# A change to a kernel

A Trainium2 kernel in raw Bass. Each change is traced through the code before it is run; then its result is given, and at the end why.

## The inputs

From the reference program:

~~~python
kernel_name = 'mk_prb_d1_jaxref_r8_709e4a'
_drawn_inputs = setup_inputs
def setup_inputs(seed: int=0):
    np.random.seed(seed)
    _w = jnp.asarray
    def _L0_attn_setup():
        import jax, jax.numpy as jnp
        import numpy as np
        B, S, D = (4, 256, 256)
        H, HD = (16, 128)
        key = jax.random.key(seed)
        ks = jax.random.split(key, 5)
        sd = 1.0 / np.sqrt(D)
        return {'hidden_states': jax.random.normal(ks[0], (B, S, D), dtype=jnp.float32), 'Wq': jax.random.uniform(ks[1], (D, H * HD), jnp.float32, -sd, sd), 'Wk': jax.random.uniform(ks[2], (D, H * HD), jnp.float32, -sd, sd), 'Wv': jax.random.uniform(ks[3], (D, H * HD), jnp.float32, -sd, sd), 'Wo': jax.random.uniform(ks[4], (H * HD, D), jnp.float32, -sd, sd)}
    _L0_attn_in = _L0_attn_setup()
    def _L0_ffn_setup():
        import jax, jax.numpy as jnp
        import numpy as np
        HID = 256
        INTER = 1024
        NEXP = 8
        TOPK = 2
        EPS = 1e-05
        def _mock_fused_moe(x, selected_experts, routing_weights, expert_weight):
            y = jnp.einsum('bsh,hd->bsd', x, expert_weight)
            scale = routing_weights.sum(axis=-1, keepdims=True)
            return y * scale
        key = jax.random.key(seed)
        ks = jax.random.split(key, 6)
        s = lambda fan_in: 1.0 / np.sqrt(fan_in)
        return {'hidden_states': jax.random.normal(ks[0], (4, 512, HID), dtype=jnp.float32), 'gate_w': jax.random.uniform(ks[1], (HID, NEXP), jnp.float32, -s(HID), s(HID)), 'up_w': jax.random.uniform(ks[2], (HID, INTER), jnp.float32, -s(HID), s(HID)), 'down_w': jax.random.uniform(ks[3], (INTER, HID), jnp.float32, -s(INTER), s(INTER)), 'expert_weight': jax.random.normal(ks[4], (HID, HID), dtype=jnp.float32), 'ln_gamma': jnp.ones((HID,), jnp.float32), 'ln_beta': jnp.zeros((HID,), jnp.float32)}
    _L0_ffn_in = _L0_ffn_setup()
    _d = {'L0_attn_hidden_states': _L0_attn_in['hidden_states'], 'L0_attn_Wq': _L0_attn_in['Wq'], 'L0_attn_Wk': _L0_attn_in['Wk'], 'L0_attn_Wv': _L0_attn_in['Wv'], 'L0_attn_Wo': _L0_attn_in['Wo'], 'L0_ffn_gate_w': _L0_ffn_in['gate_w'], 'L0_ffn_up_w': _L0_ffn_in['up_w'], 'L0_ffn_down_w': _L0_ffn_in['down_w'], 'L0_ffn_expert_weight': _L0_ffn_in['expert_weight'], 'L0_ffn_ln_gamma': _L0_ffn_in['ln_gamma'], 'L0_ffn_ln_beta': _L0_ffn_in['ln_beta']}
    _x0 = _d['L0_attn_hidden_states']
    _d['L0_attn_hidden_states'] = jax.random.normal(jax.random.fold_in(jax.random.key(seed), 1), (4, 1024, 256), dtype=_x0.dtype)
    del _x0
    return _d
def setup_inputs(seed=0):
    import zlib
    import numpy as np
    out = dict(_drawn_inputs(seed))
    spreads = {'L0_ffn_ln_gamma': (1.0, 0.2), 'L0_ffn_ln_beta': (0.0, 0.1)}
    factors = {}
    for name, (base, spread) in spreads.items():
        noise = np.random.default_rng([zlib.crc32(name.encode()), seed]).standard_normal(out[name].shape)
        drawn = base * np.exp(spread * noise) if base else spread * noise
        out[name] = jnp.asarray(drawn.astype(out[name].dtype))
    for name, factor in factors.items():
        out[name] = (out[name] * factor).astype(out[name].dtype)
    return out
~~~

## The kernel

This version passes the check below. Parts that the changes do not touch are left out, as marked.

~~~python
from contextlib import ExitStack
import concourse.bass as bass
from concourse import mybir
F32 = mybir.dt.float32
F32R = mybir.dt.float32r
BF16 = mybir.dt.bfloat16
I32 = mybir.dt.int32
ALU = mybir.AluOpType
ACT = mybir.ActivationFunctionType
AX = mybir.AxisListType
P = 128
EPS = 1e-5
MASKED = -1e30
RSQRT_GUESS = float(0x5F3759DF)
NEWTON = 3
TILES = 16
SLOTS = 24
UNITS = 12
HALVES = 4
WO_UNITS = 8
PARTS = 4
SLOT_BEGIN = [0, 4, 12, 16, 24]
PART_QK0, PART_QK1, PART_V, PART_O = range(4)
PROJ_BANK, SPARE0, SPARE1, TURN0, TURN1 = range(5)
SPARES = (SPARE0, SPARE1)
def step_order(last):
    scores = {0: [4, 5], 1: [6], 2: [7], 4: [8], 5: [9], 6: [10], 8: [11],
              12: [12, 13], 13: [14], 14: [15], 16: [16], 17: [17], 18: [18], 19: [19]}
    weights = {0: PART_QK0, 3: PART_O, 6: PART_QK1, 9: PART_V}
    units = {3: [("proj", 0, PROJ_BANK), ("proj", 1, SPARE0)], 4: [("proj", 2, SPARE1)],
             7: [("wo", 0, PROJ_BANK)], 9: [("wo", 1, SPARE0)], 10: [("proj", 3, SPARE1)],
             13: [("wo", 2, PROJ_BANK)], 14: [("proj", 4, PROJ_BANK)],
             15: [("proj", 5, SPARE0), ("wo", 3, PROJ_BANK)], 16: [("proj", 6, SPARE1)],
             18: [("wo", 4, PROJ_BANK)], 20: [("wo", 5, SPARE0)],
             21: [("proj", 7, SPARE1)], 22: [("proj", 8, PROJ_BANK)], 23: [("proj", 9, SPARE1)]}
    if last:
        norms = {s: [("stats", i, None)] for i, s in enumerate((5, 7, 8, 12))}
        norms |= {16: [("normed", 0, None)], 17: [("normed", 1, None)], 18: [("xturn", 0, SPARE1)], 19: [("xturn", 1, SPARE0)]}
        moved = {13: [], 14: [], 15: [("wo", 2, PROJ_BANK), ("wo", 3, SPARE0)]}
        units = {s: moved.get(s, units.get(s, [])) + norms.get(s, []) for s in range(SLOTS)}
    order = [("turn", 0, None)]
    for s in range(SLOTS):
        first, end = s in SLOT_BEGIN, s + 1 in SLOT_BEGIN
        now = [q for q in scores.get(s, []) if not (last and q >= TILES)]
        order += [("scores", q, None) for q in now]
        order += [u for u in units.get(s, []) if not (last and u[0] == "proj")]
        if first:
            order += [("exp", q, None) for q in now[:1]]
            order.append(("turn", s + 1, None))
# ... lines 50 to 55 left out
        order.append(("pv", s, None))
        if end:
            order.append(("out", SLOT_BEGIN.index(s + 1) - 1, None))
    if not last:
        return order + [("proj", 10, SPARE0), ("proj", 11, PROJ_BANK), ("wo", 6, SPARE1), ("wo", 7, TURN1)]
    return order + [("xturn", 2, SPARE1), ("xturn", 3, PROJ_BANK), ("wo", 6, SPARE0), ("wo", 7, TURN0)]
FIRST_ORDER = [("proj", 0), ("proj", 1), ("stats", 2), ("proj", 2), ("stats", 3), ("proj", 3),
               ("scores", 0), ("exp", 0), ("proj", 4), ("scores", 1), ("exp", 1), ("proj", 5),
               ("scores", 2), ("exp", 2), ("proj", 6), ("scores", 3), ("exp", 3), ("proj", 7),
               ("proj", 8), ("normed", 1), ("proj", 9), ("proj", 10), ("proj", 11)]
def layer_kernel(nc, x, wq, wk, wv, wo, gate_w, up_w, down_w, expert_w, gamma, beta, out):
    B, S, D = x.shape
    HEADS_D = wq.shape[1]
    INTER = up_w.shape[1]
    EXPERTS = gate_w.shape[1]
    KT = D // P
    NT = S // P
    CH = 512
    NC = S // CH
    TPC = CH // P
    IT = INTER // P
    PAIRS = HEADS_D // (2 * P)
    SCALE = float(P) ** -0.5
    GW = D + EXPERTS
    assert (D, S, KT, NT, NC, IT) == (256, 1024, 2, 8, 2, 8)
    x_v = x.rearrange("b (t p) d -> b p t d", p=P)
# ... lines 82 to 86 left out
    with ExitStack() as ctx:
        def sb(name, shape, dt=F32):
            return ctx.enter_context(nc.sbuf_tensor(name, shape, dt))
        def bank(name, n=1):
            return ctx.enter_context(nc.psum_tensor(name, [P, 512 * n], F32))
        def sem(name):
            return ctx.enter_context(nc.semaphore(name))
        xT_hi, xT_lo = (sb(f"xT_{h}", [P, KT, S], F32R) for h in ("hi", "lo"))
# ... lines 95 to 101 left out
        hid_hi = [shared[:, 8192 * c:8192 * c + 4096].rearrange("p (i s) -> p i s", i=IT) for c in range(NC)]
        hid_lo = [shared[:, 8192 * c + 4096:8192 * c + 8192].rearrange("p (i s) -> p i s", i=IT) for c in range(NC)]
        prob = [sb("prob0", [P, TPC, CH]), sb("prob1", [P, TPC, S])]
        xn = prob[0][:, :, :].rearrange("p r (a d) -> p (r a) d", a=2)
        hid = prob[1][:, :, :].rearrange("p r (a s) -> p (r a) s", a=2)
        pT_hi, pT_lo = (sb(f"pT_{h}", [P, 3, CH], F32R) for h in ("hi", "lo"))
        pD_hi, pD_lo = (sb(f"pD_{h}", [P, 2 * P], F32R) for h in ("hi", "lo"))
        w_raw = sb("w_raw", [P, PARTS, 512])
        w_hi, w_lo = (sb(f"w_{h}", [P, PARTS, 512], F32R) for h in ("hi", "lo"))
        up_hi, up_lo = (sb(f"up_{h}", [P, KT, INTER], F32R) for h in ("hi", "lo"))
        down_hi, down_lo = (sb(f"down_{h}", [P, IT, D], F32R) for h in ("hi", "lo"))
        eg_hi, eg_lo = (sb(f"eg_{h}", [P, KT, GW], F32R) for h in ("hi", "lo"))
        up_raw = prob[1][:, 0:2, :]
        down_raw = prob[1][:, 2:4, :].rearrange("p r (a n) -> p (r a) n", n=D)
        acc = sb("acc", [P, NT, D])
        eg_raw = acc[:, :, :].rearrange("p t d -> p (t d)")[:, 0:KT * GW].rearrange("p (k n) -> p k n", k=KT)
        xin = sb("xin", [P, NT, D])
        y = sb("y", [P, NT, D])
        gamma_b, beta_b = sb("gamma_b", [P, D]), sb("beta_b", [P, D])
        ident = sb("ident", [P, P])
        ident_bf, mask_bf = sb("ident_bf", [P, P], BF16), sb("mask_bf", [P, P], BF16)
        stats = sb("stats", [P, NT, 6])
        mean, var, rstd, tmp, half = (sb(n, [P, NT]) for n in ("mean", "var", "rstd", "tmp", "half"))
        halves, three_halves = sb("halves", [P, NT]), sb("three_halves", [P, NT])
        mean_x, rstd_x = sb("mean_x", [P, NT]), sb("rstd_x", [P, NT])
        top8 = sb("top8", [P, NT, 8])
        top2 = sb("top2", [P, NT])
# ... lines 129 to 131 left out
        ps_out, ps_proj = bank("ps_out"), bank("ps_proj")
        banks = [ps_scores[0][:, 0:512], ps_scores[0][:, 512:1024], ps_scores[1][:, 0:512],
                 ps_scores[1][:, 512:1024], ps_turn[0][:, :], ps_turn[1][:, :], ps_out[:, :], ps_proj[:, :]]
        unit_banks = [banks[7], banks[1], banks[3], banks[4], banks[5]]
        s_const = sem("constants_made")
        s_fraw = sem("ffn_weights_loaded")
        s_fhi, s_flo = sem("ffn_weights_hi"), sem("ffn_weights_lo")
        s_xin = sem("x_loaded")
        s_raw = [sem(f"weights_loaded{p}") for p in range(PARTS)]
        s_whi, s_wlo = ([sem(f"weights_{h}{p}") for p in range(PARTS)] for h in ("hi", "lo"))
        s_dve = sem("vector_chain")
        s_xn, s_xt, s_xthi, s_xtlo = sem("xn_made"), sem("xT_made"), sem("xT_hi_made"), sem("xT_lo_made")
        s_up, s_relu, s_hid, s_hhi, s_hlo = sem("up_done"), sem("relu_made"), sem("hid_made"), sem("hid_hi_made"), sem("hid_lo_made")
        s_dn, s_y, s_yn = sem("down_done"), sem("y_made"), sem("y_normed")
        s_stats, s_moments = sem("statistics_made"), sem("moments_made")
        s_pool, s_fin = sem("pool_chain"), sem("ffn_added")
        s_proj, s_projhi, s_projlo = sem("proj_done"), sem("proj_hi_made"), sem("proj_lo_made")
        s_sc, s_max, s_exp, s_rcp = (sem(n) for n in ("scores_done", "max_made", "exp_made", "rcp_made"))
        s_pt, s_pthi, s_ptlo, s_pv = sem("turned"), sem("pT_hi_made"), sem("pT_lo_made"), sem("pv_done")
        s_othi, s_otlo = sem("oT_hi_made"), sem("oT_lo_made")
        s_wo, s_acc, s_out = sem("wo_done"), sem("acc_added"), sem("acc_loaded_or_stored")
        MOMENTS = 4 + 4 * NEWTON
        CHAIN = 2 * NT
        POOL_CHAIN = 3 * MOMENTS + 2 * NT
        def tile_of(q):
            h = q // 4
            return h, h % 2, (h // 2) % 2, q % 4, 4 * (h % 2) + q % 4
# ... lines 159 to 169 left out
        def wo_tiles(i):
            t = 4 * (i // 2 % 2) + 2 * (i % 2)
            return t, t + 1
# ... lines 173 to 178 left out
        @block.sync
        def _(sp):
            sp.dma_start(xin[:, :, :], x_v[0]).then_inc(s_xin, 16)
            sp.dma_start(up_raw, up_w.rearrange("(k p) n -> p k n", p=P)).then_inc(s_fraw, 16)
            sp.dma_start(down_raw, down_w.rearrange("(k p) n -> p k n", p=P)).then_inc(s_fraw, 16)
            sp.dma_start(eg_raw[:, :, 0:D], expert_w.rearrange("(k p) n -> p k n", p=P)).then_inc(s_out, 16)
            with nc.allow_non_contiguous_dma(reason="rows of 8 gate weights"):
                sp.dma_start(eg_raw[:, :, D:GW], gate_w.rearrange("(k p) n -> p k n", p=P)).then_inc(s_out, 16)
            sp.dma_start(gamma_b[:, :], gamma.rearrange("(a d) -> a d", a=1).broadcast_to([P, D])).then_inc(s_fraw, 16)
            sp.dma_start(beta_b[:, :], beta.rearrange("(a d) -> a d", a=1).broadcast_to([P, D])).then_inc(s_fraw, 16)
            with sp.Fori(0, B) as b:
                with sp.Fori(0, PAIRS) as g:
                    n = b * PAIRS + g
                    for h, part in ((0, PART_QK0), (1, PART_QK1)):
                        raw = w_raw[:, part, :].rearrange("p (m k c) -> p m k c", m=2, k=KT)
                        sp.wait_ge(s_wlo[part], n + 1)
                        sp.dma_start(raw[:, 0], wq_v[g, h]).then_inc(s_raw[part], 16)
                        sp.dma_start(raw[:, 1], wk_v[g, h]).then_inc(s_raw[part], 16)
                    sp.wait_ge(s_wlo[PART_V], n + 1)
                    sp.dma_start(w_raw[:, PART_V, :].rearrange("p (k c) -> p k c", k=KT), wv_v[g]).then_inc(s_raw[PART_V], 16)
                    sp.wait_ge(s_wlo[PART_O], n + 1)
                    sp.dma_start(w_raw[:, PART_O, :].rearrange("p (s c) -> p s c", s=2), wo_v[g]).then_inc(s_raw[PART_O], 16)
                sp.wait_ge(s_fin, b * NT + NT)
                sp.dma_start(xin[:, :, :], x_v[(b + 1) % B]).then_inc(s_xin, 16)
        @block.gpsimd
        def _(pool):
            for part in range(PARTS):
# ... lines 206 to 217 left out
            def split_lo(n, part):
                pool.wait_ge(s_whi[part], n + 1)
                pool.tensor_tensor(w_lo[:, part, :], w_raw[:, part, :], w_hi[:, part, :], ALU.subtract).then_inc(s_wlo[part], 1)
            before, done = 3 + MOMENTS, [3]
            def link(b, ins):
                done[0] += 1
                ins.then_inc(s_pool, 1)
                pool.wait_ge(s_pool, done[0] if b is None else b * POOL_CHAIN + before + done[0])
            def moments(b, lo, k, mean, rstd):
                ts = slice(lo, lo + k)
                st = stats[:, ts, :]
                link(b, pool.tensor_tensor(tmp[:, ts], st[:, :, 1], st[:, :, 4], ALU.subtract))
# ... lines 230 to 244 left out
                        link(b, ins)
                ins.then_inc(s_moments, 1)
            pool.wait_ge(s_stats, 1)
            moments(None, 0, NT, mean_x, rstd_x)
            pool.wait_ge(s_fraw, 64)
            with pool.Fori(0, B) as b:
                for part in (PART_QK0, PART_QK1, PART_V):
                    split_lo(b * PAIRS, part)
                done[0] = 0
                for t in range(NT):
                    if t % TPC == 0:
                        pool.wait_ge(s_stats, b * 3 + 2 + t // TPC)
                        moments(b, t, TPC, mean, rstd)
                    pool.wait_ge(s_yn, b * NT + t + 1)
                    link(b, pool.tensor_tensor(y[:, t, :], y[:, t, :], gamma_b[:, :], ALU.mult))
                    link(b, pool.tensor_tensor(y[:, t, :], y[:, t, :], beta_b[:, :], ALU.add))
                    if t == 0:
                        pool.wait_ge(s_out, b * 16 + 32)
                        pool.wait_ge(s_flo, 3)
                    pool.tensor_tensor(acc[:, t, :], y[:, t, :], xin[:, t, :], ALU.add).then_inc(s_fin, 1)
                with pool.Fori(0, PAIRS - 1) as g:
                    n = b * PAIRS + g
                    split_lo(n + 1, PART_QK0)
                    split_lo(n, PART_O)
                    split_lo(n + 1, PART_QK1)
                    split_lo(n + 1, PART_V)
                split_lo(b * PAIRS + PAIRS - 1, PART_O)
                pool.wait_ge(s_stats, b * 3 + 4)
                moments(b, 0, NT, mean_x, rstd_x)
                assert done[0] == POOL_CHAIN
        @block.tensor
        def _(pe):
            def three(ps, w_parts, m_parts, first, final):
                for i, (a, c) in enumerate(((0, 1), (1, 0), (0, 0))):
                    mm = pe.matmul(ps, w_parts[a], m_parts[c], start=first and i == 0, stop=final and i == 2)
                return mm
            def xT(k, lo, n):
                return xT_hi[:, k, lo:lo + n], xT_lo[:, k, lo:lo + n]
# ... lines 283 to 305 left out
                pe.matmul(ps[:, qs], ident_bf[:, :], mask_bf[:, :], start=False, stop=True).then_inc(s_sc, 1)
            def step(b, n, last):
                free = {PROJ_BANK: (s_projlo, n * UNITS + UNITS), SPARE0: (s_projlo, n * UNITS + UNITS - 1), SPARE1: (s_acc, n * WO_UNITS + 1),
                        TURN0: (s_ptlo, n * SLOTS + SLOTS - 1), TURN1: (s_ptlo, n * SLOTS + SLOTS)}
                for kind, i, where in step_order(last):
                    if kind == "scores":
                        if i == 8:
# ... lines 313 to 364 left out
                        pe.wait_ge(*free[where])
                        x_transposed(unit_banks[where], b + 1, i)
                        free[where] = (s_xtlo, b * 4 + 4 + i + 1)
            def x_transposed(ps, b, g):
                pe.wait_ge(s_xn, b * NT + TPC * (g // 2 + 1))
                for r in range(TPC):
                    mm = pe.transpose(ps[:, r * P:(r + 1) * P], xn[:, TPC * (g // 2) + r, (g % 2) * P:(g % 2 + 1) * P], ident[:, :])
                mm.then_inc(s_xt, 1)
            pe.wait_ge(s_const, 2)
            for g in range(4):
                x_transposed(banks[4 + g], 0, g)
            with pe.Fori(0, B) as b:
                n0 = b * PAIRS
                pe.wait_ge(s_acc, n0 * WO_UNITS + 1)
                pe.wait_ge(s_flo, 1)
                for e in range(NC * IT):
                    c, i = e // IT, e % IT
                    if i == 0:
                        pe.wait_ge(s_xtlo, b * 4 + 2 * (c + 1))
                    if e >= 4:
                        pe.wait_ge(s_relu, b * 16 + e - 3)
                    for k in range(KT):
                        w = slice(i * P, (i + 1) * P)
                        mm = three(banks[e % 4], (up_hi[:, k, w], up_lo[:, k, w]), xT(k, c * CH, CH), k == 0, k == KT - 1)
                    mm.then_inc(s_up, 1)
                for t in range(NT):
                    c = t // TPC
                    toks = slice((t % TPC) * P, (t % TPC + 1) * P)
                    if t == 0:
                        pe.wait_ge(s_relu, b * 16 + 16)
                        pe.wait_ge(s_flo, 3)
                    if t >= 2:
                        pe.wait_ge(s_y, b * NT + t - 1)
                    for k in range(KT):
                        three(banks[2 + t % 2][:, 0:GW], xT(k, t * P, P), (eg_hi[:, k, :], eg_lo[:, k, :]), k == 0, k == KT - 1)
                    if t % TPC == 0:
                        pe.wait_ge(s_hlo, b * 16 + 8 * (c + 1))
                    for i in range(IT):
                        mm = three(banks[t % 2][:, 0:D], (hid_hi[c][:, i, toks], hid_lo[c][:, i, toks]),
                                   (down_hi[:, i, :], down_lo[:, i, :]), i == 0, i == IT - 1)
                    mm.then_inc(s_dn, 1)
                for kind, i in FIRST_ORDER:
# ... lines 407 to 423 left out
        def _(act):
            def hi(dst, src, scale=1.0):
                return act.activation(dst, src, ACT.Copy, scale=scale)
            def weights_hi(n, part):
                act.wait_ge(s_raw[part], n * (32 if part <= PART_QK1 else 16) + (32 if part <= PART_QK1 else 16))
                hi(w_hi[:, part, :], w_raw[:, part, :]).then_inc(s_whi[part], 1)
# ... lines 430 to 439 left out
            def step(b, n, last):
                for kind, i, where in step_order(last):
                    if kind == "exp":
                        exp(n, i)
                    elif kind == "turn":
                        dst, _, at = turned(i)
                        act.wait_ge(s_pt, n * SLOTS + i + 1)
                        hi(dst, ps_turn[i % 2][:, at:CH]).then_inc(s_pthi, 1)
                    elif kind == "out":
                        act.wait_ge(s_pv, n * SLOTS + SLOT_BEGIN[i + 1])
                        hi(oT_hi[:, i // 2, (i % 2) * CH:(i % 2 + 1) * CH], ps_out[:, :]).then_inc(s_othi, 1)
                    elif kind == "weights":
                        if i == PART_O:
                            act.wait_ge(s_acc, n * WO_UNITS + 1)
                        weights_hi(n if i == PART_O else n + 1, i)
                    elif kind == "proj":
                        proj_hi(unit_banks[where], n + 1, i)
                    elif kind == "xturn":
                        x_hi(unit_banks[where], b + 1, i)
            def x_hi(ps, b, g):
                act.wait_ge(s_xt, b * 4 + g + 1)
                hi(xT_hi[:, g % 2, (g // 2) * CH:(g // 2 + 1) * CH], ps).then_inc(s_xthi, 1)
            act.wait_ge(s_fraw, 64)
            act.wait_ge(s_out, 32)
            hi(up_hi[:, :, :], up_raw).then_inc(s_fhi, 1)
            hi(down_hi[:, :, :], down_raw).then_inc(s_fhi, 1)
            hi(eg_hi[:, :, :], eg_raw).then_inc(s_fhi, 1)
            for g in range(4):
                x_hi(banks[4 + g], 0, g)
            act.wait_ge(s_flo, 3)
            with act.Fori(0, B) as b:
                n0 = b * PAIRS
                for part in (PART_QK0, PART_QK1, PART_V):
                    weights_hi(n0, part)
                def hidden_hi(e):
                    act.wait_ge(s_hid, b * 16 + e + 1)
                    hi(hid_hi[e // IT][:, e % IT, :], hid[:, e % IT, :]).then_inc(s_hhi, 1)
# ... lines 477 to 480 left out
                    act.activation(hid[:, e % IT, :], banks[e % 4], ACT.Relu).then_inc(s_relu, 1)
                    if e > 0:
                        hidden_hi(e - 1)
                hidden_hi(NC * IT - 1)
                for kind, i in FIRST_ORDER:
                    if kind == "exp":
                        exp(n0, i)
# ... lines 488 to 496 left out
        def _(dve):
# ... lines 498 to 510 left out
            def step(b, n, last):
                for kind, i, where in step_order(last):
# ... lines 513 to 532 left out
                            last_add = dve.scalar_tensor_tensor(out=acc[:, t, :], in0=unit_banks[where][:, a * D:(a + 1) * D],
                                                                scalar=prob_rcp[:, q:q + 1], in1=acc[:, t, :], op0=ALU.mult, op1=ALU.add)
                        last_add.then_inc(s_acc, 1)
                    elif kind == "stats":
                        if i == 0:
                            dve.wait_ge(s_xin, b * 16 + 32)
                        ins = statistics(xin, 2 * i)
                        if i == NT // 2 - 1:
                            ins.then_inc(s_stats, 1)
                    elif kind == "normed":
                        if i == 0:
                            dve.wait_ge(s_moments, b * 3 + 4)
                        normed(i)
                    elif kind == "xturn":
                        x_lo(unit_banks[where], b + 1, i)
            dve.memset(ps_out[:, 0:1], 0.0).then_inc(s_otlo, 1)
            dve.memset(ps_proj[:, 0:1], 0.0).then_inc(s_acc, 1)
            dve.memset(pD_hi[:, 0:P].bitcast(F32), 0.0).then_inc(s_dve, 1)
            dve.memset(pD_lo[:, 0:P].bitcast(F32), 0.0).then_inc(s_dve, 1)
            before, done = 2, [2]
            def link(b, ins):
                done[0] += 1
                ins.then_inc(s_dve, 1)
                dve.wait_ge(s_dve, done[0] if b is None else b * CHAIN + before + done[0])
            def statistics(src, t):
                dve.bn_stats(stats[:, t, :], src[:, t, :])
                return dve.bn_stats(stats[:, t + 1, :], src[:, t + 1, :])
            def normed(half_of_tiles):
                for t in range(TPC * half_of_tiles, TPC * (half_of_tiles + 1)):
                    dve.tensor_scalar(xn[:, t, :], xin[:, t, :], mean_x[:, t:t + 1], rstd_x[:, t:t + 1],
                                      ALU.subtract, ALU.mult).then_inc(s_xn, 1)
            def x_lo(ps, b, g):
                dst = slice((g // 2) * CH, (g // 2 + 1) * CH)
                dve.wait_ge(s_xthi, b * 4 + g + 1)
                dve.tensor_tensor(xT_lo[:, g % 2, dst], ps, xT_hi[:, g % 2, dst], ALU.subtract).then_inc(s_xtlo, 1)
            dve.wait_ge(s_xin, 16)
            for i in range(NT // 2):
                last = statistics(xin, 2 * i)
            last.then_inc(s_stats, 1)
            for i, (raw, h_, l_) in enumerate(((up_raw, up_hi, up_lo), (down_raw, down_hi, down_lo), (eg_raw, eg_hi, eg_lo))):
                dve.wait_ge(s_fhi, i + 1)
                dve.tensor_tensor(l_[:, :, :], raw, h_[:, :, :], ALU.subtract).then_inc(s_flo, 1)
            dve.wait_ge(s_moments, 1)
            normed(0)
            normed(1)
            for g in range(4):
                x_lo(banks[4 + g], 0, g)
            with dve.Fori(0, B) as b:
                n0 = b * PAIRS
                done[0] = 0
                def feed_forward_sum(t):
                    dve.wait_ge(s_dn, b * NT + t + 1)
                    dve.tensor_copy(y[:, t, :], banks[t % 2][:, 0:D])
                    link(b, dve.max(top8[:, t, :], banks[2 + t % 2][:, D:GW]))
                    link(b, dve.tensor_tensor(top2[:, t:t + 1], top8[:, t, 0:1], top8[:, t, 1:2], ALU.add))
                    dve.scalar_tensor_tensor(out=y[:, t, :], in0=banks[2 + t % 2][:, 0:D], scalar=top2[:, t:t + 1], in1=y[:, t, :],
                                             op0=ALU.mult, op1=ALU.add).then_inc(s_y, 1)
                def normed_y(c):
                    dve.wait_ge(s_moments, b * 3 + 2 + c)
                    for t in range(TPC * c, TPC * (c + 1)):
                        dve.tensor_scalar(y[:, t, :], y[:, t, :], mean[:, t:t + 1], rstd[:, t:t + 1],
                                          ALU.subtract, ALU.mult).then_inc(s_yn, 1)
                def hidden_lo(e):
                    dve.wait_ge(s_hhi, b * 16 + e + 1)
                    dve.tensor_tensor(hid_lo[e // IT][:, e % IT, :], hid[:, e % IT, :], hid_hi[e // IT][:, e % IT, :],
                                      ALU.subtract).then_inc(s_hlo, 1)
# ... lines 599 to 602 left out
                    if e > 0:
                        hidden_lo(e - 1)
                hidden_lo(NC * IT - 1)
                for t in range(NT):
                    feed_forward_sum(t)
                    if t == TPC - 1 or t == NT - 1:
                        dve.wait_ge(s_y, b * NT + t + 1)
                    if t == TPC - 1:
                        statistics(y, 0)
                        statistics(y, 2).then_inc(s_stats, 1)
                    if t == 5:
                        normed_y(0)
                for kind, i in FIRST_ORDER:
                    if kind == "scores":
                        maximum(n0, i)
                    elif kind == "proj":
                        proj_lo(banks[4 + i % 4], n0, i)
                    elif kind == "stats":
                        ins = statistics(y, 2 * i)
                        if i == NT // 2 - 1:
                            ins.then_inc(s_stats, 1)
                    elif kind == "normed":
                        normed_y(i)
                with dve.Fori(0, PAIRS - 1) as g:
                    step(b, b * PAIRS + g, False)
                step(b, b * PAIRS + PAIRS - 1, True)
                assert done[0] == CHAIN
_INS = ["L0_attn_hidden_states", "L0_attn_Wq", "L0_attn_Wk", "L0_attn_Wv", "L0_attn_Wo", "L0_ffn_gate_w",
        "L0_ffn_up_w", "L0_ffn_down_w", "L0_ffn_expert_weight", "L0_ffn_ln_gamma", "L0_ffn_ln_beta"]
def kernel(**inputs):
# ... lines 633 to 638 left out
    for name in _INS:
        a = _np.ascontiguousarray(inputs[name])
        arrays[f"in_{name}_dram"] = a
        args.append(nc.dram_tensor(f"in_{name}_dram", a.shape, _mybir.dt.from_np(a.dtype), kind="ExternalInput").ap())
    shape = inputs[_INS[0]].shape
    out = nc.dram_tensor("out_0_dram", shape, _mybir.dt.float32, kind="ExternalOutput").ap()
# ... lines 645 to 648 left out
~~~

## The check

Each version is built for the chip and then run in the instruction-level simulator with its race detector on. The run must end, and the outputs must be finite and agree with the reference within bounds. A version can fail by a data race, a semaphore race, a deadlock, NaN or inf, wrong values, a read of memory that it has not written, or a refusal by the build. The simulator fills memory that was never written with NaN and refuses most reads of bytes that still belong to an earlier tile.

## Change 1, to the kernel above

~~~diff
--- before.py
+++ after.py
@@ -21,7 +21,7 @@
 PARTS = 4
 SLOT_BEGIN = [0, 4, 12, 16, 24]
 PART_QK0, PART_QK1, PART_V, PART_O = range(4)
-PROJ_BANK, SPARE0, SPARE1, TURN0, TURN1 = range(5)
+PROJ_BANK, SPARE0, SPARE1, TURN1 = range(4)
 SPARES = (SPARE0, SPARE1)
 def step_order(last):
     scores = {0: [4, 5], 1: [6], 2: [7], 4: [8], 5: [9], 6: [10], 8: [11],
@@ -34,16 +34,14 @@
              18: [("wo", 4, PROJ_BANK)], 20: [("wo", 5, SPARE0)],
              21: [("proj", 7, SPARE1)], 22: [("proj", 8, PROJ_BANK)], 23: [("proj", 9, SPARE1)]}
     if last:
-        norms = {s: [("stats", i, None)] for i, s in enumerate((5, 7, 8, 12))}
-        norms |= {16: [("normed", 0, None)], 17: [("normed", 1, None)], 18: [("xturn", 0, SPARE1)], 19: [("xturn", 1, SPARE0)]}
-        moved = {13: [], 14: [], 15: [("wo", 2, PROJ_BANK), ("wo", 3, SPARE0)]}
-        units = {s: moved.get(s, units.get(s, [])) + norms.get(s, []) for s in range(SLOTS)}
+        units = {s: [u if u[0] != "proj" else ("xturn", u[1], u[2]) if u[1] < 4 else ("expert", u[1] - 4, u[2])
+                     for u in some] for s, some in units.items()}
     order = [("turn", 0, None)]
     for s in range(SLOTS):
         first, end = s in SLOT_BEGIN, s + 1 in SLOT_BEGIN
         now = [q for q in scores.get(s, []) if not (last and q >= TILES)]
         order += [("scores", q, None) for q in now]
-        order += [u for u in units.get(s, []) if not (last and u[0] == "proj")]
+        order += units.get(s, [])
         if first:
             order += [("exp", q, None) for q in now[:1]]
             order.append(("turn", s + 1, None))
@@ -56,9 +54,11 @@
         order.append(("pv", s, None))
         if end:
             order.append(("out", SLOT_BEGIN.index(s + 1) - 1, None))
-    if not last:
-        return order + [("proj", 10, SPARE0), ("proj", 11, PROJ_BANK), ("wo", 6, SPARE1), ("wo", 7, TURN1)]
-    return order + [("xturn", 2, SPARE1), ("xturn", 3, PROJ_BANK), ("wo", 6, SPARE0), ("wo", 7, TURN0)]
+    if last:
+        order += [("expert", 6, SPARE0), ("expert", 7, PROJ_BANK)]
+    else:
+        order += [("proj", 10, SPARE0), ("proj", 11, PROJ_BANK)]
+    return order + [("wo", 6, SPARE1), ("wo", 7, TURN1)]
 FIRST_ORDER = [("proj", 0), ("proj", 1), ("stats", 2), ("proj", 2), ("stats", 3), ("proj", 3),
                ("scores", 0), ("exp", 0), ("proj", 4), ("scores", 1), ("exp", 1), ("proj", 5),
                ("scores", 2), ("exp", 2), ("proj", 6), ("scores", 3), ("exp", 3), ("proj", 7),
@@ -102,7 +102,6 @@
         hid_hi = [shared[:, 8192 * c:8192 * c + 4096].rearrange("p (i s) -> p i s", i=IT) for c in range(NC)]
         hid_lo = [shared[:, 8192 * c + 4096:8192 * c + 8192].rearrange("p (i s) -> p i s", i=IT) for c in range(NC)]
         prob = [sb("prob0", [P, TPC, CH]), sb("prob1", [P, TPC, S])]
-        xn = prob[0][:, :, :].rearrange("p r (a d) -> p (r a) d", a=2)
         hid = prob[1][:, :, :].rearrange("p r (a s) -> p (r a) s", a=2)
         pT_hi, pT_lo = (sb(f"pT_{h}", [P, 3, CH], F32R) for h in ("hi", "lo"))
         pD_hi, pD_lo = (sb(f"pD_{h}", [P, 2 * P], F32R) for h in ("hi", "lo"))
@@ -120,7 +119,7 @@
         gamma_b, beta_b = sb("gamma_b", [P, D]), sb("beta_b", [P, D])
         ident = sb("ident", [P, P])
         ident_bf, mask_bf = sb("ident_bf", [P, P], BF16), sb("mask_bf", [P, P], BF16)
-        stats = sb("stats", [P, NT, 6])
+        stats, stats_x = sb("stats", [P, NT, 6]), sb("stats_x", [P, NT, 6])
         mean, var, rstd, tmp, half = (sb(n, [P, NT]) for n in ("mean", "var", "rstd", "tmp", "half"))
         halves, three_halves = sb("halves", [P, NT]), sb("three_halves", [P, NT])
         mean_x, rstd_x = sb("mean_x", [P, NT]), sb("rstd_x", [P, NT])
@@ -132,9 +131,9 @@
         ps_out, ps_proj = bank("ps_out"), bank("ps_proj")
         banks = [ps_scores[0][:, 0:512], ps_scores[0][:, 512:1024], ps_scores[1][:, 0:512],
                  ps_scores[1][:, 512:1024], ps_turn[0][:, :], ps_turn[1][:, :], ps_out[:, :], ps_proj[:, :]]
-        unit_banks = [banks[7], banks[1], banks[3], banks[4], banks[5]]
+        unit_banks = [banks[7], banks[1], banks[3], banks[5]]
         s_const = sem("constants_made")
-        s_fraw = sem("ffn_weights_loaded")
+        s_upraw, s_downraw, s_gamma = sem("up_loaded"), sem("down_loaded"), sem("gamma_beta_loaded")
         s_fhi, s_flo = sem("ffn_weights_hi"), sem("ffn_weights_lo")
         s_xin = sem("x_loaded")
         s_raw = [sem(f"weights_loaded{p}") for p in range(PARTS)]
@@ -142,16 +141,17 @@
         s_dve = sem("vector_chain")
         s_xn, s_xt, s_xthi, s_xtlo = sem("xn_made"), sem("xT_made"), sem("xT_hi_made"), sem("xT_lo_made")
         s_up, s_relu, s_hid, s_hhi, s_hlo = sem("up_done"), sem("relu_made"), sem("hid_made"), sem("hid_hi_made"), sem("hid_lo_made")
-        s_dn, s_y, s_yn = sem("down_done"), sem("y_made"), sem("y_normed")
+        s_eg, s_egread = sem("expert_done"), sem("expert_read")
+        s_dn, s_top2, s_y, s_yn = sem("down_done"), sem("top2_made"), sem("y_made"), sem("y_normed")
         s_stats, s_moments = sem("statistics_made"), sem("moments_made")
         s_pool, s_fin = sem("pool_chain"), sem("ffn_added")
         s_proj, s_projhi, s_projlo = sem("proj_done"), sem("proj_hi_made"), sem("proj_lo_made")
         s_sc, s_max, s_exp, s_rcp = (sem(n) for n in ("scores_done", "max_made", "exp_made", "rcp_made"))
         s_pt, s_pthi, s_ptlo, s_pv = sem("turned"), sem("pT_hi_made"), sem("pT_lo_made"), sem("pv_done")
         s_othi, s_otlo = sem("oT_hi_made"), sem("oT_lo_made")
-        s_wo, s_acc, s_out = sem("wo_done"), sem("acc_added"), sem("acc_loaded_or_stored")
+        s_accx = sem("acc_is_x")
+        s_wo, s_acc, s_out = sem("wo_done"), sem("acc_added"), sem("expert_loaded_acc_stored")
         MOMENTS = 4 + 4 * NEWTON
-        CHAIN = 2 * NT
         POOL_CHAIN = 3 * MOMENTS + 2 * NT
         def tile_of(q):
             h = q // 4
@@ -179,13 +179,15 @@
         @block.sync
         def _(sp):
             sp.dma_start(xin[:, :, :], x_v[0]).then_inc(s_xin, 16)
-            sp.dma_start(up_raw, up_w.rearrange("(k p) n -> p k n", p=P)).then_inc(s_fraw, 16)
-            sp.dma_start(down_raw, down_w.rearrange("(k p) n -> p k n", p=P)).then_inc(s_fraw, 16)
             sp.dma_start(eg_raw[:, :, 0:D], expert_w.rearrange("(k p) n -> p k n", p=P)).then_inc(s_out, 16)
             with nc.allow_non_contiguous_dma(reason="rows of 8 gate weights"):
                 sp.dma_start(eg_raw[:, :, D:GW], gate_w.rearrange("(k p) n -> p k n", p=P)).then_inc(s_out, 16)
-            sp.dma_start(gamma_b[:, :], gamma.rearrange("(a d) -> a d", a=1).broadcast_to([P, D])).then_inc(s_fraw, 16)
-            sp.dma_start(beta_b[:, :], beta.rearrange("(a d) -> a d", a=1).broadcast_to([P, D])).then_inc(s_fraw, 16)
+            sp.dma_start(up_raw, up_w.rearrange("(k p) n -> p k n", p=P)).then_inc(s_upraw, 16)
+            sp.dma_start(down_raw, down_w.rearrange("(k p) n -> p k n", p=P)).then_inc(s_downraw, 16)
+            sp.dma_start(gamma_b[:, :], gamma.rearrange("(a d) -> a d", a=1).broadcast_to([P, D])).then_inc(s_gamma, 16)
+            sp.dma_start(beta_b[:, :], beta.rearrange("(a d) -> a d", a=1).broadcast_to([P, D])).then_inc(s_gamma, 16)
+            sp.wait_ge(s_xt, 4)
+            sp.dma_start(xin[:, :, :], x_v[1 % B]).then_inc(s_xin, 16)
             with sp.Fori(0, B) as b:
                 with sp.Fori(0, PAIRS) as g:
                     n = b * PAIRS + g
@@ -198,8 +200,8 @@
                     sp.dma_start(w_raw[:, PART_V, :].rearrange("p (k c) -> p k c", k=KT), wv_v[g]).then_inc(s_raw[PART_V], 16)
                     sp.wait_ge(s_wlo[PART_O], n + 1)
                     sp.dma_start(w_raw[:, PART_O, :].rearrange("p (s c) -> p s c", s=2), wo_v[g]).then_inc(s_raw[PART_O], 16)
-                sp.wait_ge(s_fin, b * NT + NT)
-                sp.dma_start(xin[:, :, :], x_v[(b + 1) % B]).then_inc(s_xin, 16)
+                sp.wait_ge(s_xt, b * 4 + 8)
+                sp.dma_start(xin[:, :, :], x_v[(b + 2) % B]).then_inc(s_xin, 16)
         @block.gpsimd
         def _(pool):
             for part in range(PARTS):
@@ -223,7 +225,7 @@
                 done[0] += 1
                 ins.then_inc(s_pool, 1)
                 pool.wait_ge(s_pool, done[0] if b is None else b * POOL_CHAIN + before + done[0])
-            def moments(b, lo, k, mean, rstd):
+            def moments(b, stats, lo, k, mean, rstd):
                 ts = slice(lo, lo + k)
                 st = stats[:, ts, :]
                 link(b, pool.tensor_tensor(tmp[:, ts], st[:, :, 1], st[:, :, 4], ALU.subtract))
@@ -245,23 +247,30 @@
                         link(b, ins)
                 ins.then_inc(s_moments, 1)
             pool.wait_ge(s_stats, 1)
-            moments(None, 0, NT, mean_x, rstd_x)
-            pool.wait_ge(s_fraw, 64)
+            moments(None, stats_x, 0, NT, mean_x, rstd_x)
+            pool.wait_ge(s_gamma, 32)
+            pool.wait_ge(s_flo, 1)
             with pool.Fori(0, B) as b:
                 for part in (PART_QK0, PART_QK1, PART_V):
                     split_lo(b * PAIRS, part)
                 done[0] = 0
+                pool.wait_ge(s_out, b * 16 + 32)
+                pool.dma_start(acc[:, :, :], x_v[b]).then_inc(s_accx, 16)
+                done[0] = 0
+                pool.wait_ge(s_stats, b * 3 + 2)
+                moments(b, stats_x, 0, NT, mean_x, rstd_x)
                 for t in range(NT):
                     if t % TPC == 0:
-                        pool.wait_ge(s_stats, b * 3 + 2 + t // TPC)
-                        moments(b, t, TPC, mean, rstd)
+                        pool.wait_ge(s_moments, b * 3 + 2 + t // TPC)
+                        pool.wait_ge(s_stats, b * 3 + 3 + t // TPC)
+                        moments(b, stats, t, TPC, mean, rstd)
                     pool.wait_ge(s_yn, b * NT + t + 1)
                     link(b, pool.tensor_tensor(y[:, t, :], y[:, t, :], gamma_b[:, :], ALU.mult))
                     link(b, pool.tensor_tensor(y[:, t, :], y[:, t, :], beta_b[:, :], ALU.add))
                     if t == 0:
-                        pool.wait_ge(s_out, b * 16 + 32)
-                        pool.wait_ge(s_flo, 3)
-                    pool.tensor_tensor(acc[:, t, :], y[:, t, :], xin[:, t, :], ALU.add).then_inc(s_fin, 1)
+                        pool.wait_ge(s_accx, b * 16 + 16)
+                    pool.tensor_tensor(acc[:, t, :], y[:, t, :], acc[:, t, :], ALU.add).then_inc(s_fin, 1)
+                assert done[0] == POOL_CHAIN
                 with pool.Fori(0, PAIRS - 1) as g:
                     n = b * PAIRS + g
                     split_lo(n + 1, PART_QK0)
@@ -269,9 +278,6 @@
                     split_lo(n + 1, PART_QK1)
                     split_lo(n + 1, PART_V)
                 split_lo(b * PAIRS + PAIRS - 1, PART_O)
-                pool.wait_ge(s_stats, b * 3 + 4)
-                moments(b, 0, NT, mean_x, rstd_x)
-                assert done[0] == POOL_CHAIN
         @block.tensor
         def _(pe):
             def three(ps, w_parts, m_parts, first, final):
@@ -306,7 +312,7 @@
                 pe.matmul(ps[:, qs], ident_bf[:, :], mask_bf[:, :], start=False, stop=True).then_inc(s_sc, 1)
             def step(b, n, last):
                 free = {PROJ_BANK: (s_projlo, n * UNITS + UNITS), SPARE0: (s_projlo, n * UNITS + UNITS - 1), SPARE1: (s_acc, n * WO_UNITS + 1),
-                        TURN0: (s_ptlo, n * SLOTS + SLOTS - 1), TURN1: (s_ptlo, n * SLOTS + SLOTS)}
+                        TURN1: (s_ptlo, n * SLOTS + SLOTS)}
                 for kind, i, where in step_order(last):
                     if kind == "scores":
                         if i == 8:
@@ -365,42 +371,57 @@
                         pe.wait_ge(*free[where])
                         x_transposed(unit_banks[where], b + 1, i)
                         free[where] = (s_xtlo, b * 4 + 4 + i + 1)
+                    elif kind == "expert":
+                        pe.wait_ge(*free[where])
+                        expert_products(unit_banks[where], b + 1, i)
+                        free[where] = (s_egread, b * NT + NT + i + 1)
             def x_transposed(ps, b, g):
                 pe.wait_ge(s_xn, b * NT + TPC * (g // 2 + 1))
                 for r in range(TPC):
-                    mm = pe.transpose(ps[:, r * P:(r + 1) * P], xn[:, TPC * (g // 2) + r, (g % 2) * P:(g % 2 + 1) * P], ident[:, :])
+                    mm = pe.transpose(ps[:, r * P:(r + 1) * P], xin[:, TPC * (g // 2) + r, (g % 2) * P:(g % 2 + 1) * P], ident[:, :])
                 mm.then_inc(s_xt, 1)
+            def expert_products(ps, b, t):
+                pe.wait_ge(s_xtlo, b * 4 + 2 * (t // TPC) + 2)
+                for k in range(KT):
+                    mm = three(ps[:, 0:GW], xT(k, t * P, P), (eg_hi[:, k, :], eg_lo[:, k, :]), k == 0, k == KT - 1)
+                mm.then_inc(s_eg, 1)
             pe.wait_ge(s_const, 2)
             for g in range(4):
                 x_transposed(banks[4 + g], 0, g)
+            pe.wait_ge(s_flo, 1)
+            for t in range(NT):
+                if t >= 4:
+                    pe.wait_ge(s_egread, t - 3)
+                expert_products(banks[t % 4], 0, t)
             with pe.Fori(0, B) as b:
                 n0 = b * PAIRS
-                pe.wait_ge(s_acc, n0 * WO_UNITS + 1)
-                pe.wait_ge(s_flo, 1)
+                pe.wait_ge(s_flo, 2)
                 for e in range(NC * IT):
                     c, i = e // IT, e % IT
-                    if i == 0:
-                        pe.wait_ge(s_xtlo, b * 4 + 2 * (c + 1))
+                    if e == 0:
+                        pe.wait_ge(s_egread, b * NT + 5)
+                    if e == 1:
+                        pe.wait_ge(s_egread, b * NT + NT)
+                    if e == 3:
+                        pe.wait_ge(s_acc, n0 * WO_UNITS + 1)
                     if e >= 4:
                         pe.wait_ge(s_relu, b * 16 + e - 3)
                     for k in range(KT):
                         w = slice(i * P, (i + 1) * P)
                         mm = three(banks[e % 4], (up_hi[:, k, w], up_lo[:, k, w]), xT(k, c * CH, CH), k == 0, k == KT - 1)
                     mm.then_inc(s_up, 1)
+                pe.wait_ge(s_flo, 3)
                 for t in range(NT):
                     c = t // TPC
                     toks = slice((t % TPC) * P, (t % TPC + 1) * P)
-                    if t == 0:
-                        pe.wait_ge(s_relu, b * 16 + 16)
-                        pe.wait_ge(s_flo, 3)
-                    if t >= 2:
-                        pe.wait_ge(s_y, b * NT + t - 1)
-                    for k in range(KT):
-                        three(banks[2 + t % 2][:, 0:GW], xT(k, t * P, P), (eg_hi[:, k, :], eg_lo[:, k, :]), k == 0, k == KT - 1)
+                    if t < 4:
+                        pe.wait_ge(s_relu, b * 16 + 13 + t)
+                    else:
+                        pe.wait_ge(s_y, b * NT + t - 3)
                     if t % TPC == 0:
                         pe.wait_ge(s_hlo, b * 16 + 8 * (c + 1))
                     for i in range(IT):
-                        mm = three(banks[t % 2][:, 0:D], (hid_hi[c][:, i, toks], hid_lo[c][:, i, toks]),
+                        mm = three(banks[t % 4][:, 0:D], (hid_hi[c][:, i, toks], hid_lo[c][:, i, toks]),
                                    (down_hi[:, i, :], down_lo[:, i, :]), i == 0, i == IT - 1)
                     mm.then_inc(s_dn, 1)
                 for kind, i in FIRST_ORDER:
@@ -459,18 +480,17 @@
             def x_hi(ps, b, g):
                 act.wait_ge(s_xt, b * 4 + g + 1)
                 hi(xT_hi[:, g % 2, (g // 2) * CH:(g // 2 + 1) * CH], ps).then_inc(s_xthi, 1)
-            act.wait_ge(s_fraw, 64)
             act.wait_ge(s_out, 32)
+            hi(eg_hi[:, :, :], eg_raw).then_inc(s_fhi, 1)
+            act.wait_ge(s_upraw, 16)
             hi(up_hi[:, :, :], up_raw).then_inc(s_fhi, 1)
-            hi(down_hi[:, :, :], down_raw).then_inc(s_fhi, 1)
-            hi(eg_hi[:, :, :], eg_raw).then_inc(s_fhi, 1)
             for g in range(4):
                 x_hi(banks[4 + g], 0, g)
+            act.wait_ge(s_downraw, 16)
+            hi(down_hi[:, :, :], down_raw).then_inc(s_fhi, 1)
             act.wait_ge(s_flo, 3)
             with act.Fori(0, B) as b:
                 n0 = b * PAIRS
-                for part in (PART_QK0, PART_QK1, PART_V):
-                    weights_hi(n0, part)
                 def hidden_hi(e):
                     act.wait_ge(s_hid, b * 16 + e + 1)
                     hi(hid_hi[e // IT][:, e % IT, :], hid[:, e % IT, :]).then_inc(s_hhi, 1)
@@ -481,6 +501,8 @@
                     act.activation(hid[:, e % IT, :], banks[e % 4], ACT.Relu).then_inc(s_relu, 1)
                     if e > 0:
                         hidden_hi(e - 1)
+                    if e >= NC * IT - 3:
+                        weights_hi(n0, (PART_QK0, PART_QK1, PART_V)[e - NC * IT + 3])
                 hidden_hi(NC * IT - 1)
                 for kind, i in FIRST_ORDER:
                     if kind == "exp":
@@ -533,62 +555,56 @@
                             last_add = dve.scalar_tensor_tensor(out=acc[:, t, :], in0=unit_banks[where][:, a * D:(a + 1) * D],
                                                                 scalar=prob_rcp[:, q:q + 1], in1=acc[:, t, :], op0=ALU.mult, op1=ALU.add)
                         last_add.then_inc(s_acc, 1)
-                    elif kind == "stats":
+                    elif kind == "expert":
                         if i == 0:
-                            dve.wait_ge(s_xin, b * 16 + 32)
-                        ins = statistics(xin, 2 * i)
-                        if i == NT // 2 - 1:
-                            ins.then_inc(s_stats, 1)
-                    elif kind == "normed":
-                        if i == 0:
-                            dve.wait_ge(s_moments, b * 3 + 4)
-                        normed(i)
+                            dve.wait_ge(s_fin, b * NT + NT)
+                        expert_read(unit_banks[where], b + 1, i)
                     elif kind == "xturn":
                         x_lo(unit_banks[where], b + 1, i)
             dve.memset(ps_out[:, 0:1], 0.0).then_inc(s_otlo, 1)
             dve.memset(ps_proj[:, 0:1], 0.0).then_inc(s_acc, 1)
             dve.memset(pD_hi[:, 0:P].bitcast(F32), 0.0).then_inc(s_dve, 1)
             dve.memset(pD_lo[:, 0:P].bitcast(F32), 0.0).then_inc(s_dve, 1)
-            before, done = 2, [2]
-            def link(b, ins):
-                done[0] += 1
-                ins.then_inc(s_dve, 1)
-                dve.wait_ge(s_dve, done[0] if b is None else b * CHAIN + before + done[0])
-            def statistics(src, t):
+            def statistics(stats, src, t):
                 dve.bn_stats(stats[:, t, :], src[:, t, :])
                 return dve.bn_stats(stats[:, t + 1, :], src[:, t + 1, :])
             def normed(half_of_tiles):
                 for t in range(TPC * half_of_tiles, TPC * (half_of_tiles + 1)):
-                    dve.tensor_scalar(xn[:, t, :], xin[:, t, :], mean_x[:, t:t + 1], rstd_x[:, t:t + 1],
+                    dve.tensor_scalar(xin[:, t, :], xin[:, t, :], mean_x[:, t:t + 1], rstd_x[:, t:t + 1],
                                       ALU.subtract, ALU.mult).then_inc(s_xn, 1)
             def x_lo(ps, b, g):
                 dst = slice((g // 2) * CH, (g // 2 + 1) * CH)
                 dve.wait_ge(s_xthi, b * 4 + g + 1)
                 dve.tensor_tensor(xT_lo[:, g % 2, dst], ps, xT_hi[:, g % 2, dst], ALU.subtract).then_inc(s_xtlo, 1)
+            def expert_read(ps, b, t):
+                dve.wait_ge(s_eg, b * NT + t + 1)
+                dve.tensor_copy(y[:, t, :], ps[:, 0:D])
+                dve.max(top8[:, t, :], ps[:, D:GW]).then_inc(s_egread, 1)
             dve.wait_ge(s_xin, 16)
             for i in range(NT // 2):
-                last = statistics(xin, 2 * i)
+                last = statistics(stats_x, xin, 2 * i)
             last.then_inc(s_stats, 1)
-            for i, (raw, h_, l_) in enumerate(((up_raw, up_hi, up_lo), (down_raw, down_hi, down_lo), (eg_raw, eg_hi, eg_lo))):
+            def ffn_weights_lo(i, raw, h_, l_):
                 dve.wait_ge(s_fhi, i + 1)
                 dve.tensor_tensor(l_[:, :, :], raw, h_[:, :, :], ALU.subtract).then_inc(s_flo, 1)
+            ffn_weights_lo(0, eg_raw, eg_hi, eg_lo)
+            ffn_weights_lo(1, up_raw, up_hi, up_lo)
             dve.wait_ge(s_moments, 1)
             normed(0)
             normed(1)
             for g in range(4):
                 x_lo(banks[4 + g], 0, g)
+            for t in range(NT):
+                expert_read(banks[t % 4], 0, t)
+            ffn_weights_lo(2, down_raw, down_hi, down_lo)
             with dve.Fori(0, B) as b:
                 n0 = b * PAIRS
-                done[0] = 0
                 def feed_forward_sum(t):
                     dve.wait_ge(s_dn, b * NT + t + 1)
-                    dve.tensor_copy(y[:, t, :], banks[t % 2][:, 0:D])
-                    link(b, dve.max(top8[:, t, :], banks[2 + t % 2][:, D:GW]))
-                    link(b, dve.tensor_tensor(top2[:, t:t + 1], top8[:, t, 0:1], top8[:, t, 1:2], ALU.add))
-                    dve.scalar_tensor_tensor(out=y[:, t, :], in0=banks[2 + t % 2][:, 0:D], scalar=top2[:, t:t + 1], in1=y[:, t, :],
+                    dve.scalar_tensor_tensor(out=y[:, t, :], in0=y[:, t, :], scalar=top2[:, t:t + 1], in1=banks[t % 4][:, 0:D],
                                              op0=ALU.mult, op1=ALU.add).then_inc(s_y, 1)
                 def normed_y(c):
-                    dve.wait_ge(s_moments, b * 3 + 2 + c)
+                    dve.wait_ge(s_moments, b * 3 + 3 + c)
                     for t in range(TPC * c, TPC * (c + 1)):
                         dve.tensor_scalar(y[:, t, :], y[:, t, :], mean[:, t:t + 1], rstd[:, t:t + 1],
                                           ALU.subtract, ALU.mult).then_inc(s_yn, 1)
@@ -603,14 +619,26 @@
                     if e > 0:
                         hidden_lo(e - 1)
                 hidden_lo(NC * IT - 1)
+                dve.wait_ge(s_egread, b * NT + NT)
+                dve.tensor_tensor(top2[:, :], top8[:, :, 0], top8[:, :, 1], ALU.add).then_inc(s_top2, 1)
+                dve.wait_ge(s_top2, b + 1)
+                dve.wait_ge(s_xin, b * 16 + 32)
                 for t in range(NT):
                     feed_forward_sum(t)
+                    if t < NT // 2:
+                        last = statistics(stats_x, xin, 2 * t)
+                        if t == NT // 2 - 1:
+                            last.then_inc(s_stats, 1)
                     if t == TPC - 1 or t == NT - 1:
                         dve.wait_ge(s_y, b * NT + t + 1)
                     if t == TPC - 1:
-                        statistics(y, 0)
-                        statistics(y, 2).then_inc(s_stats, 1)
+                        statistics(stats, y, 0)
+                        statistics(stats, y, 2).then_inc(s_stats, 1)
                     if t == 5:
+                        dve.wait_ge(s_moments, b * 3 + 2)
+                        normed(0)
+                        normed(1)
+                    if t == 6:
                         normed_y(0)
                 for kind, i in FIRST_ORDER:
                     if kind == "scores":
@@ -618,7 +646,7 @@
                     elif kind == "proj":
                         proj_lo(banks[4 + i % 4], n0, i)
                     elif kind == "stats":
-                        ins = statistics(y, 2 * i)
+                        ins = statistics(stats, y, 2 * i)
                         if i == NT // 2 - 1:
                             ins.then_inc(s_stats, 1)
                     elif kind == "normed":
@@ -626,7 +654,6 @@
                 with dve.Fori(0, PAIRS - 1) as g:
                     step(b, b * PAIRS + g, False)
                 step(b, b * PAIRS + PAIRS - 1, True)
-                assert done[0] == CHAIN
 _INS = ["L0_attn_hidden_states", "L0_attn_Wq", "L0_attn_Wk", "L0_attn_Wv", "L0_attn_Wo", "L0_ffn_gate_w",
         "L0_ffn_up_w", "L0_ffn_down_w", "L0_ffn_expert_weight", "L0_ffn_ln_gamma", "L0_ffn_ln_beta"]
 def kernel(**inputs):
~~~

### Trace

1. The hunks in order.
- `TURN0` goes; `unit_banks` becomes banks 7, 1, 3, 5.
- `step_order(last)`: proj 0-3 become `xturn`, proj 4-11 become `expert` 0-7, in the same banks.
- `xn` goes; `stats_x` is new; `s_fraw` splits into `s_upraw`, `s_downraw`, `s_gamma`; `s_eg`, `s_egread`, `s_top2`, `s_accx` are new.
- SP: loads reordered; `xin` is loaded two batches ahead, behind `s_xt`.
- Pool: a DMA of `x_v[b]` into `acc`; the x moments move ahead of the y moments; `acc = y + acc`.
- PE: transposes read `xin`; `expert_products` is new; up waits change; down uses `banks[t % 4]`.
- ACT: hi order is eg, up, down; `weights_hi` moves into the relu loop.
- DVE: `expert_read`, in-place `normed`, one `top2` add, x statistics inside the down loop, the `link` chain removed.

2. `xin`. The prologue reload waits `s_xt >= 4`: all four transposes have read `xin`, and these waited `s_xn` 4 and 8, after the in-place `normed`. The statistics reads precede `s_stats` 1, then `s_moments` 1, then `normed`. In the loop `s_xt >= b*4+8` is reached by xturn 3 of batch b (prologue 4, plus 4 per batch). `dve.wait_ge(s_xin, b*16+32)` is load number b+2, which holds `x_v[(b+1) % B]`. Load b+3 cannot issue before the xturns that follow this wait, so one load at a time is in flight on `s_xin`.

3. Counts of `s_stats` and `s_moments`. The prologue gives 1 each. Per batch DVE increments for x (b*3+2), y tiles 0-3 (b*3+3), y tiles 4-7 (b*3+4). Pool waits b*3+2, b*3+3, b*3+4. Moments give b*3+2 (x), b*3+3, b*3+4; DVE waits b*3+2 before `normed` and `b*3+3+c` in `normed_y`. The new `pool.wait_ge(s_moments, b*3+2+t//TPC)` orders the reuse of `tmp`. Chain: three moments plus 2*NT links equals `POOL_CHAIN`. `stats_x` is rewritten in batch b after `normed` of the previous round, which waited for the moments that read it. `mean_x` is rewritten after `s_stats` b*3+2, which DVE raises a whole batch after those `normed` reads.

4. The DMA into `acc`. Does it overwrite `eg_raw`, which aliases `acc`? `pool.wait_ge(s_flo, 1)` now means the eg lo, which waited `s_fhi` 1, so both readers are done. For b >= 1, `pool.wait_ge(s_out, b*16+32)` counts the store of batch b-1. The add waits `s_accx >= b*16+16`, with one DMA in flight. GpSimd may issue a DMA into SBUF. The store line itself is left out.

5. Prologue banks. PE writes expert t into `banks[t % 4]`; t = 4 waits `s_egread` 1, t = 7 waits 4. Both `expert_read` instructions read PSUM on DVE only, and the increment sits on the later one. `GW` = 264 fits one bank. Up at b = 0: e = 0 (bank 0, last read by t = 4) waits 5; e = 1 waits 8, covering banks 1-3. Deadlock? DVE runs eg lo, up lo, normed, x_lo, expert_read, down lo; ACT runs eg hi, up hi, x_hi, down hi; PE needs `s_flo` 1, then 2, then 3. Every wait has an earlier producer. ACT's `s_flo >= 3` still guards `hid` over `up_raw` and `down_raw`.

6. Up at b >= 1. The last step leaves SPARE0 (bank 1) with expert 6 and SPARE1 (bank 3) with wo 6; TURN1 (bank 5) takes wo 7. e = 1 waits `s_egread` b*8+8, covering expert 6. e = 3 waits `s_acc >= n0*8+1`, all wo adds. Banks 0 and 2 held scores; e = 0 waits only for expert 4 of the last step. Their readers, maximum and exp, precede turns and pv that PE executed earlier, and those waits are in left-out lines.

7. The removed wait `pe.wait_ge(s_acc, n0*WO_UNITS+1)` at e = 0 also stood before ACT's writes to `hid` (over `prob[1]`) and `hid_hi` (over `shared`). Relu e = 0 now follows only up e = 0, and `hidden_hi(0)` follows relu 1. The wo 6 and wo 7 matmuls come before up e = 0 in PE order, and the Trainium skill page "TensorE: Matmul & The Clock Gate" states that matmuls end in program order, so `s_up` covers PE's reads. The wo adds on DVE read `prob_rcp`, PSUM and `acc`, none shown as aliased with `hid` or `hid_hi`. What else `shared` holds is left out.

8. The removed `s_xtlo` wait before up. `expert_products` for t = 4 already waited `s_xtlo >= b*4+4`, earlier in PE order. The overwrite of `xT` now comes at slots 3, 4 and 10 of the last step. Its readers on PE are up, proj and the earlier `expert_products`, all issued before these transposes; `x_hi` waits `s_xt`, so it lands after them. The last step has no proj. `s_xn >= (b+1)*8+4` is met by `normed` at t = 5.

9. The last step's banks. Each xturn and expert waits `free[where]` and sets it to `s_xtlo` `b*4+4+i+1` or `s_egread` `b*8+8+i+1`. For b = 0, expert 0 sets 9, the prologue having given 8. The DVE order follows the same list, so no cycle appears. The waits of the next batch's FIRST_ORDER proj on banks 4-7 are left out; PROJ_BANK (expert 7) is covered by the e = 1 wait, bank 5 by e = 3. The trailing order now matches the non-last order.

10. `y`, `top8`, `top2`. `expert_read` i = 0 waits `s_fin >= b*8+8`, after Pool's last read of `y`. `top2` waits `s_egread` b*8+8, and `s_top2` b+1 guards the pointer read; the skill page "VectorE: DVE Perf Modes" warns that a same-engine read-after-write needs a semaphore, and both are present. The `tensor_copy` into `y` carries no increment, but the following `max` does on the same in-order queue, and `feed_forward_sum` reads after that wait. The sum is `y*top2 + down`, as before; one PSUM input only. `top8` is rewritten in the last step, long after `top2` completed.

11. Down banks. t < 4 waits `s_relu` b*16+13+t: bank t was last used by e = 12+t, count 13+t. t >= 4 waits `s_y` b*8+t-3, tile t-4. Correct. Scores 0 then reuses bank 0 in FIRST_ORDER; its wait is left out. Before, banks 0-3 were all last read by tiles 6 and 7; now by tiles 4-7, so a wait for all `s_y` still covers them.

12. ACT `weights_hi` at e = 13-15 writes `w_hi` after relus that follow all earlier PE reads. Pool's `split_lo` waits `s_whi` first, and needs nothing that blocks ACT. SP's raw loads wait `s_wlo` only, behind `s_xt` b*4+8 of the previous batch.

13. No printed line gives a certain fault. The riskiest new access is the DMA into `acc`, closed by `s_flo >= 1` and `s_out >= b*16+32`; next is the earlier start of up, closed by the `s_egread` and `s_acc` waits. Residual risk lies in left-out waits and in semaphore-race checks on the new counts. The forecast is a pass.

Verdict before the run: it passes the check (chance of passing: 62 in 100).

### Result

The version failed with a semaphore race.

~~~text
SemaphoreRace: The program ends on core 0 but no engine of the core is ordered after these semaphore increments. Wait for each on core 0 before the program ends (a plain Pool drain also waits for Pool's own DMAs):
  semaphore $106 x_loaded: SP (I-114) (incremented it to 96)
~~~

## Trying a fix

The message says that SP's increment of `s_xin` ("x_loaded") to 96 has no engine ordered after it. With B = 4, the load of `x_v[0]` gives 16, the new prologue reload 32, and the four reloads in the loop 48, 64, 80 and 96. The only later wait, `dve.wait_ge(s_xin, b * 16 + 32)`, reaches 80 at b = 3. Before the change there was one load fewer and 80 was the total; `sp.dma_start(xin[:, :, :], x_v[1 % B])` set the fault off. A repair can wait for 96 before the program ends. After SP's loop it holds back no other load, whereas a wait inside the loop would delay the next batch's weight loads. The other new DMA counts are waited for in full: `s_accx` 64, `s_gamma` 32, `s_upraw` 16, `s_downraw` 16.

~~~diff
--- before.py
+++ after.py
@@ -203,4 +203,5 @@
                 sp.wait_ge(s_xt, b * 4 + 8)
                 sp.dma_start(xin[:, :, :], x_v[(b + 2) % B]).then_inc(s_xin, 16)
+            sp.wait_ge(s_xin, B * 16 + 32)
         @block.gpsimd
         def _(pool):
~~~

SP waits for all six loads, 4 * 16 + 32 = 96, so it is ordered after the last increment. The wait cannot deadlock: the last load needs only `s_xt` 20, which xturn 3 of the last batch gives, and nothing later depends on SP. The message lists one semaphore only. What remains is a fault that this check hid, such as wrong values or a wait in a left-out line; a run that reached its end makes that less likely. Chance of passing: 88 in 100.

The patched version passed the check.

The run confirms the missing wait. It does not show how a chip takes the patched version, which was not run there. The added wait cures the fault: SP now ends only after the last load has landed. SP stays occupied until then, and every prefetch in the loop stays as it was. The same wait after DVE's loop over `b` would also do.

## Why change 1 failed

The rule comes from the message: every DMA's semaphore increment must have an engine of the core ordered after it before the program ends. Before the change the wait in the `stats` branch of the last step gave that order, because in the last batch it asked for the full total. By the Trainium skill page "DMA: Bandwidth & Descriptors", the full count means that all data has landed. No printed instruction reads the last load, so the output does not depend on it.

The trace in hindsight. Step 2 held the right counts and stopped one trip early. It states that "`dve.wait_ge(s_xin, b*16+32)` is load number b+2" and that "one load at a time is in flight". Both are true. It checked that each wait has a load, and assumed without checking that each load has a wait. Following SP past its last `s_xt` wait would have shown a load with no DVE wait after it. The diff prints an added prologue load, while the DVE wait keeps its constant.

Step 13 is therefore false in "No printed line gives a certain fault": the unawaited increment occurs on every schedule. It mentioned semaphore checks only as residual risk.

To carry over. When a prefetch is moved further ahead in a loop, total the increments on its DMA semaphore through the last trip and compare the total with the highest wait on it. A trailing wrap-around load that nothing consumes still needs an engine of the core ordered after its full count before the program ends (for instance by a wait or, for one of Pool's own DMAs, a plain Pool drain), unless it is not issued at all.
